# A change to a kernel

A Trainium2 kernel in raw Bass. Each change is traced through the code before it is run; then its result is given, and at the end why.

## The inputs

From the reference program:

~~~python
kernel_name = 'mk_early_fusion_d2_tok_img1024_r4_3d11f0'
~~~

The reference program's inputs, by name, type and shape:

~~~text
x: float32 [16, 3, 128, 128]
txt: float32 [16, 77, 256]
L0_tok_Wp: float32 [256, 768]
L0_tok_b: float32 [256]
L0_attn_Wq: float32 [256, 512]
L0_attn_Wkv: float32 [256, 1024]
L0_attn_Wo: float32 [512, 256]
L0_ffn_w_gate: float32 [256, 8]
L0_ffn_w_gate_up: float32 [8, 256, 2048]
L0_ffn_w_down: float32 [8, 1024, 256]
L1_attn_wq: float32 [256, 256]
L1_attn_wk: float32 [256, 256]
L1_attn_wv: float32 [256, 256]
L1_attn_wo_w: float32 [256, 256]
L1_attn_wo_b: float32 [256]
L1_ffn_attn_mask: bool [1024, 1024]
L1_ffn_Wg: float32 [256, 16]
L1_ffn_Wq: float32 [16, 256, 64]
L1_ffn_bq: float32 [16, 64]
L1_ffn_Wkv: float32 [16, 256, 128]
L1_ffn_bkv: float32 [16, 128]
L1_ffn_Wo: float32 [16, 64, 256]
L1_ffn_bo: float32 [256]
L1_ffn_ln_g: float32 [256]
L1_ffn_ln_b: float32 [256]
~~~

## The kernel

This version passes the check below. Parts that the changes do not touch are left out, as marked.

~~~python
import concourse.bass as bass
from concourse import mybir
from contextlib import ExitStack
IMAGES = 16
PATCHES = 64
TEXT = 77
SEQ = PATCHES + TEXT
D = 256
P = 128
KC = D // P
TILES = -(-IMAGES * SEQ // P)
ROWS = TILES * P
# ... lines 13 to 23 left out
EXPERTS = 8
F = 1024
FK = F // P
SLOT_TILES = 43
SLOTS = SLOT_TILES * P
# ... lines 29 to 39 left out
XT_AT = 536
assert all(((b + 1) * SEQ - 1) // P <= min(b + 2, TILES - 1) for b in range(IMAGES))
assert SLOT_TILES >= (2 * ROWS + EXPERTS * (P - 1)) // P and POS >= SEQ and TILES % (2 * GROUPS) == 0
# ... lines 43 to 62 left out
def fusion_kernel(nc, patches, txt, pos_table, row_vectors, w_tok, w_qkv0, w_o0, w_gate, w_gu, w_down,
# ... lines 64 to 67 left out
    with ctx:
# ... lines 69 to 73 left out
        def over(name, buffer, at, width):
            return nc.alloc_sbuf_tensor_at(name, [P, width], f32, offset=starts[buffer] + 4 * at)[:, :]
# ... lines 76 to 86 left out
        psum = ctx.enter_context(nc.psum_tensor("psum", [P, 8, 512], f32))
# ... lines 88 to 94 left out
        tile_no = const[:, C_TILE:C_TILE + SLOT_TILES]
# ... lines 96 to 109 left out
        big = sb("big", [P, 8 * ROWS])
# ... lines 111 to 115 left out
        moe_tab = sb("moe_tab", [1, 3, SLOT_TILES], i32)
# ... lines 117 to 121 left out
        work = sb("work", [P, 10020])
        def f32r(x):
            return x.bitcast(mybir.dt.float32r)
        sems = {}
        def S(name):
            if name not in sems:
                sems[name] = ctx.enter_context(nc.semaphore(name))
            return sems[name]
        def view(base, at, *shape):
            n = 1
            for x in shape:
                n *= x
            v = base[:, at:at + n]
            if len(shape) == 1:
                return v
            names = "abcd"[:len(shape)]
            return v.rearrange(f"p ({' '.join(names)}) -> p {' '.join(names)}", **dict(zip(names, shape)))
        xn = view(xbuf, 0, 2, D)
        xT = view(xbuf, XT_AT, 2, KC, P)
        wqkv_sb = view(wqkv, 0, KC, 3 * INNER)
        wqkv1_sb = view(wqkv, 0, KC, 3 * D)
        wo1_sb = view(wqkv, KC * 3 * D, KC, D)
        wtok_sb = view(big, 0, PK, D)
# ... lines 145 to 147 left out
        xTh = view(over("xT_high", "xbuf", XT_AT, 2 * D), 0, 2, KC, P)
        x0Tl = view(over("x0T_low", "work", 4400, 2 * D), 0, 2, KC, P)
        w0high = view(over("w0_high", "wexp", 0, KC * 3 * INNER), 0, KC, 3 * INNER)
        w0low = view(over("w0_low", "wexp", KC * 3 * INNER, KC * 3 * INNER), 0, KC, 3 * INNER)
        qkT = view(big, 0, 8, ROWS)
# ... lines 153 to 178 left out
        top2 = view(wqkv, ROUTE + 484, TILES, 2)
        mask = view(wqkv, ROUTE + 520, TILES, EXPERTS)
        MIX = ROUTE + 520 + E8
        lg = view(wqkv, MIX, TILES, EXPERTS)
        first_of = view(wqkv, MIX + E8, 4, EXPERTS)
        lead = view(wqkv, MIX + E8 + 32, 4)
        place8 = view(wqkv, MIX + E8 + 36, 4, EXPERTS)
        at8 = view(wqkv, MIX + E8 + 68, 4, 2, EXPERTS)
        newton = view(wqkv, MIX + E8 + 132, 2, 2)
        nt = view(wqkv, MIX + E8 + 136, EXPERTS)
        endf = view(wqkv, MIX + E8 + 144, EXPERTS)
        startf = view(wqkv, MIX + E8 + 152, EXPERTS)
        shiftf = view(wqkv, MIX + E8 + 160, EXPERTS)
        lastj = view(wqkv, MIX + E8 + 168, 1)
        tiles_i = view(wqkv, MIX + E8 + 170, 2).bitcast(i32)
        odd_i = view(wqkv, MIX + E8 + 172, 2).bitcast(i32)
        assert MIX + E8 + 206 <= KC * 3 * INNER
        cmp = view(work, 2048, EXPERTS, TILES)
        sum8 = view(work, 2048, EXPERTS, EXPERTS)
        jm = view(work, 2240, SLOT_TILES)
        ej = view(work, 2288, SLOT_TILES)
        ej2 = view(work, 2336, SLOT_TILES)
        fromj = view(work, 2384, SLOT_TILES)
        cmpj = view(work, 2432, SLOT_TILES, EXPERTS)
        atj = view(work, 2784, SLOT_TILES, EXPERTS)
        to_ys = view(work, 3136, TILES, 2, EXPERTS)
        xsl = view(work, 9216, 2, ROW)
        gate_of = view(work, 9760, SLOT_TILES)
        xTl = view(over("xT_low", "xbuf", 0, 2 * D), 0, 2, KC, P)
        hidTh = view(over("hidT_high", "work", 7680, 1024), 0, 2, 4, P)
        hidTl = view(over("hidT_low", "work", 0, 1024), 0, 2, 4, P)
        wraw = view(big, 0, EXPW)
        wraw0 = view(wexp, 0, EXPW)
        whigh = over("w_high", "wexp", 0, 2 * EXPW)
        wlow = over("w_low", "big", EXPW, 2 * EXPW)
# ... lines 214 to 219 stand in the diff
        rp = view(work, 544, 2, 3, P)
        ra = view(work, 1312, 2, 2, P)
        rb = view(work, 1824, 2, 2, P)
        qkr = view(work, 2336, 2, 4, P)
        kblk = view(wexp, 0, 2, 2, HG // 2, SEQ)
        quarter = view(wexp, 2256, HG // 2)
        unit_mask = view(wexp, 2264, HG)
        vraw = view(wexp, 4512, 2, 2 * HG * V1)
        vdiag = view(wexp, 5056, 2, 2, HG, V1)
        qblk = view(wexp, 5600, 2, 2, RQ)
        wr = view(wexp, 6016, 2, SEQ)
        wrT = view(wexp, 6298, 2, 2, RQ)
        avr = view(wexp, 6714, 2, HG, DH1)
        mr = view(wexp, 6970, 2)
        rr = view(wexp, 6972, 2)
        a1r = view(wexp, 6974, 2, 2, DH1)
        wts = view(big, 0, 2, 2, HG * SEQ)
        UNIT = 4 * SEQ
        FIRST_AT, LAST_AT = (0, UNIT + 4 * REST), (4 * P, UNIT)
        wT = view(big, 4512, 2, H1, P)
        wTr = view(big, 8608, 2, 2, P)
        q1 = view(work, 3360, 2, 2, P)
        k1 = view(work, 1312, 2, 2, SEQ)
        v1m = view(work, 3924, 2, H1, V1)
        vT = view(work, 0, 4, P)
        strips = ident.rearrange("p (c d) -> p c d", c=4)[:, :, 0:V1]
        a1m = view(work, 5012, 2, H1, DH1)
        max1 = view(work, 6036, 2, 4)
        rs1 = view(work, 6052, H1)
        a1T_in = view(wexp, 7200, TILES, D)
        x3 = view(big, TILES * D, TILES, D)
        stg = view(work, 0, GT, 6)
        mvg = view(work, 40, GT, 2)
        rg = view(work, 56, GT)
        lg3 = view(work, 512, TILES, HF)
        pT = view(work, 800, 3 * P)
        uT = view(work, 1184, 3 * P)
        oT = view(work, 1568, 3 * P)
        m3 = view(work, 1952, 3 * GB)
        sel = view(work, 1980, TILES, HF)
        selb = view(work, 2268, 2, GB, HF)
        sel_all = view(work, 2524, TILES, P)
        hgT = view(big, 2 * TILES * D, KC, HF, POS)
        x3T = view(work, 4828, 2, KC, P)
        wf = view(wexp, 0, 2, KC, 3, 2 * DHF)
        wof = view(wexp, 1536, 2, D)
        bf = view(wexp, 2048, PAIRS, 3)
        hgp = view(wexp, 2072, 2, KC, 2, SEQ)
        qf = view(wexp, 3200, SEQ)
        kf = view(wexp, 3341, SEQ)
        vf = view(wexp, 10500, 2, SEQ)
        ef = view(wexp, 3623, SEQ)
        af = view(wexp, 3764, 2, SEQ)
        mf = view(wexp, 4046, 2)
        rf = view(wexp, 4048, 2)
        aofm = view(wexp, 4052, 2, 2, D)
        aofr = view(wexp, 5076, 2, 2, D)
        o1 = view(big, 0, TILES, D)
        aofl = view(big, 2 * TILES * D, TILES, D)
        ys_slot = tok[:, :, :].bitcast(i32)
        AHEAD = 2
        LASTB = SEQ - (TILES - 1) * GB
        def by_position(rows_d, width):
            return bass.AP(rows_d.tensor, 0, [[width, POS], [SEQ * width, IMAGES], [1, width]])
        A1_CHUNKS = ((0, 2), (2, 6), (6, 12), (12, 18))
        def image_columns(x, c, lo, hi, b):
            return x.rearrange("p c (n i) -> p c n i", i=IMAGES)[:, c, lo:hi, ds(b, 1)].rearrange("p n o -> p (n o)")
        def image_rows(rows_d, lo, hi, b):
# ... lines 288 to 293 stand in the diff
        ADDED = LOW_ADDED + 16 * (TILES // RING)
        TOTALS, PROBS_T, CHOICES = 1, 2, 3
        W0_HIGH, EXP_HEADS = 1, 2
        FILLS, VRAW_ZERO, H_BIAS = 5, 6, 7
        DID = {name: n + 1 for n, name in enumerate((
            "w0low_ready",
            "pads_ready",
            "tables_ready",
            "down0_low",
            "ys_slot_ready",
            "ys_tab_ready",
            "v1_ones",
            "lg3_ready",
            "pr3_ready",
            "oT_ready"))}
        def images_of(t):
            return min(((t + 1) * P - 1) // SEQ, IMAGES - 1) + 1
        def residual_read(b):
            return b - 1 + max(0, (b - 3) // 2)
        def logits_read(b):
            return residual_read(b) + 1
        LASTB0 = IMAGES - 1
        assert TILES == IMAGES + 2 and all(images_of(t) <= t + 1 for t in range(TILES - 2)) and images_of(TILES - 3) < IMAGES
        block = ctx.enter_context(nc.Block())
        @block.sync
        def _(sp):
            sp.dma_start(wtok_sb, w_tok).then_inc(S("pt_ld0"), 16)
            for n in range(IMAGES // 4):
                sp.dma_start(pt_places[n].rearrange("p o k n -> p o (k n)"), patches[2 * n:2 * n + 2, :, :, :].rearrange("o p k n -> p o (k n)")).then_inc(S(f"pt_ld{n}"), 16)
                if n == 0:
                    sp.dma_start(posb, pos_table).then_inc(S("tables_ld"), 16)
                    sp.dma_start(rowv[:, 0, :], row_vectors[:, 0, :]).then_inc(S("tables_ld"), 16)
            def load_group(g, tiles):
                for s in range(2):
                    sp.wait_ge(S(f"tok_st{s}"), 32 * ((tiles + 1 - s) // 2))
                sp.dma_start(h[:, g * GT:(g + 1) * GT, :], h0_d[g * GT * P:(g + 1) * GT * P, :].rearrange("(t p) d -> p t d", p=P)).then_inc(S(f"h_ld{g}"), 16)
# ... lines 330 to 353 left out
            sp.dma_start(wqkv1_sb, w_qkv1).then_inc(S("weights_ld"), 16)
# ... lines 355 to 370 left out
            for j in range(SLOT_TILES):
# ... lines 372 to 419 left out
            for n, (lo, hi) in enumerate(A1_CHUNKS):
# ... lines 421 to 448 left out
                    sp.dma_start(out.rearrange("s b d -> b s d")[SEQ - LASTB:SEQ, :, :], o1[0:LASTB * IMAGES, t, :]).then_inc(S("out_st"), 16)
            sp.wait_ge(S("out_st"), 16 * TILES)
        @block.gpsimd
        def _(pool):
            nc.gpsimd.memset(zeros[:, :], 0.0).then_inc(S("pool_did"), 1)
            nc.gpsimd.memset(ones[:, :], 1.0).then_inc(S("pool_did"), 1)
            nc.gpsimd.memset(minus16[:, :], -16.0).then_inc(S("pool_did"), 1)
            nc.gpsimd.memset(eps[:, :], 1e-5).then_inc(S("pool_did"), 1)
            nc.gpsimd.memset(half[:, :], 0.5).then_inc(S("pool_did"), 1)
            def scatter(t):
                pool.wait_ge(S("slot_ready"), t + 1)
                for k in range(2):
                    nc.gpsimd.indirect_dma_start(xs_d, bass.IndirectOffsetOnAxis(slot[:, t, k:k + 1], 0), xn2_row(t), None).then_inc(S(f"xs_st{t % RING}"), 16)
            for n, (at, w_) in enumerate(((0, w_gu[0, :, 0:2048]), (2048, w_gu[0, :, 2048:4096]), (4096, w_down[0, :, :]))):
                pool.wait_ge(S("v0_ps"), 2 * n + 1)
                nc.gpsimd.dma_start(wraw0[:, at:at + 2048], w_).then_inc(S("wexp_ld"), 16)
            for t in range(TILES):
                scatter(t)
            pool.wait_ge(S("product_ps"), TILES)
            for s in range(2):
                pool.wait_ge(S(f"xsl_ld{s}"), 16)
            load_expert(nc, S, wraw, w_gu, w_down, 1)
            pool.wait_ge(S("wexp_ready"), 1)
            pool.wait_ge(S("dve_did"), DID["down0_low"])
            for e in range(1, EXPERTS):
                at = ((e + 1) % 2) * EXPW
                pool.wait_ge(S("wexp_ld"), 32 * e + 48)
                if e >= 2:
                    done = pool.value_load(end_tab[0:1, e - 2:e - 1], min_val=2, max_val=2 * SLOT_TILES + 2)
                    pool.wait_ge(S("dn_ps"), done)
                    pool.sem_inc(S("passed"), 1)
                nc.gpsimd.tensor_copy(f32r(whigh[:, at:at + EXPW]), wraw).then_inc(S("split"), 1)
                pool.wait_ge(S("split"), e + 3)
                nc.gpsimd.tensor_tensor(f32r(wlow[:, at:at + EXPW]), wraw, whigh[:, at:at + EXPW], ALU.subtract).then_inc(S("wexp_ready"), 1)
                if e + 1 < EXPERTS:
# ... lines 484 to 489 stand in the diff
                    stored = pool.value_load(ys_tab[0:1, k, s:s + 1], min_val=16, max_val=16 * (SLOT_TILES // 2 + 2))
                    pool.wait_ge(S(f"ys_st{s}"), stored)
                    pool.sem_inc(S("passed"), 1)
                for r in range(RING):
                    pool.wait_ge(S(f"xs_st{r}"), LOW_ADDED if k else SCATTERED)
                for t in range(TILES):
                    nc.gpsimd.indirect_dma_start(h[:, t, :], None, ys_d, bass.IndirectOffsetOnAxis(ys_slot[:, t, k:k + 1], 0),
                                                 compute_op=ALU.add).then_inc(S(f"xs_st{t // (TILES // RING)}"), 16)
            pool.wait_ge(S("dve_did"), DID["v1_ones"])
            pool.wait_ge(S("qkT1_ready"), TILES + 2)
            nc.gpsimd.memset(wrT[:, 1, :, :], 0.0)
            nc.gpsimd.memset(vraw, 0.0).then_inc(S("pool_did"), 1)
            def add_bias1(tiles, n):
                return nc.gpsimd.tensor_tensor(h[:, tiles, :], h[:, tiles, :], rowv[:, 1, :].unsqueeze(1).to_broadcast([P, n, D]), ALU.add)
            pool.wait_ge(S("xn1_ready"), TILES)
            with pool.Fori(0, IMAGES // 2) as i:
                for s in range(2):
                    b = 2 * i + s
                    pool.wait_ge(S("sr_ps"), b + 1)
                    nc.gpsimd.tensor_copy(q1[:, s, :, :], qkT1.rearrange("p c (n i) -> p c n i", i=IMAGES)[:, 0:2, 0:P, ds(b, 1)].rearrange("p c n o -> p c (n o)"))
                    for g in range(2):
                        nc.gpsimd.tensor_tensor(kblk[:, s, g, :, :], image_columns(qkT1, 2 + g, 0, SEQ, b).unsqueeze(1).to_broadcast([P, HG // 2, SEQ]),
                                                quarter.unsqueeze(2).to_broadcast([P, HG // 2, SEQ]), ALU.mult)
                    for g in range(2):
                        m = nc.gpsimd.tensor_tensor(qblk[:, s, g, :].rearrange("p (h i) -> p h i", h=HG),
                                                    image_columns(qkT1, g, P, SEQ, b).unsqueeze(1).to_broadcast([P, HG, REST]),
                                                    unit_mask.unsqueeze(2).to_broadcast([P, HG, REST]), ALU.mult)
                    m.then_inc(S("q1_ready"), 1)
                    pool.wait_ge(S(f"v1_ld{s}"), 32 * (i + 1))
                    pool.wait_ge(S("pv1_ps"), b + 1)
                    nc.gpsimd.tensor_tensor(vdiag[:, s, :, :, :], vraw[:, s, :].rearrange("p (g h v) -> p g h v", g=2, h=HG),
                                            restmask.unsqueeze(1).unsqueeze(3).to_broadcast([P, 2, HG, V1]), ALU.mult).then_inc(S("vdiag_ready"), 1)
                    add_bias1(ds(b, 1), 1)
            add_bias1(slice(IMAGES, TILES), TILES - IMAGES).then_inc(S("pool_did"), 1)
            for t in range(TILES):
# ... lines 525 to 537 left out
        def _(act):
# ... lines 539 to 552 left out
            nc.scalar.activation(f32r(w0high), wqkv_sb, ACT.Copy).then_inc(S("act_did"), 1)
# ... lines 554 to 557 left out
            def keep_qkT(t):
                for a in range(2):
                    act.wait_ge(S("qkT_ps"), 2 * t + a + 5)
                    nc.scalar.activation(qkT[:, 4 * a:4 * a + 4, ds(t * P, P)],
                                         psum[:, 6 + a, :].rearrange("p (k n) -> p k n", k=4), ACT.Copy).then_inc(S("qkT_ready"), 1)
            def keep_xT(t, s):
                act.wait_ge(S("xT_ps"), t + 1)
                nc.scalar.activation(f32r(xTh[:, s, :, :]), psum[:, 5, 0:D].rearrange("p (k n) -> p k n", k=KC), ACT.Copy).then_inc(S("xT_ready"), 1)
            def qkv_step(t, s, i, first=False, last=False):
                if not last:
# ... lines 568 to 570 left out
                nc.scalar.activation(vst[:, s, :], psum[:, 4, :], ACT.Copy).then_inc(S("v0_ready"), 1)
# ... lines 572 to 589 left out
            qkv_step(TILES - 1, 1, TILES // 2 - 1, last=True)
# ... lines 591 to 602 left out
            def keep_vs0(b):
# ... lines 604 to 606 left out
                nc.scalar.activation(vs[:, b % 2, :, :, :].rearrange("p c x n -> p c (x n)"), psum[:, 4:8, 0:2 * SEQ], ACT.Copy).then_inc(S("vs0_kept"), 1)
# ... lines 608 to 618 left out
            def keep_x2T(t, bank):
# ... lines 620 to 622 left out
                nc.scalar.activation(xT[:, :, :, :], psum[:, bank, :].rearrange("p (t k n) -> p t k n", t=2, k=KC), ACT.Copy).then_inc(S("rowsT_ready"), 2)
            def split_first(n):
                act.wait_ge(S("wexp_ld"), 16 * 3)
                w = slice(2048 * n, 2048 * n + 2048)
                nc.scalar.activation(f32r(whigh[:, EXPW:][:, w]), wraw0[:, w], ACT.Copy).then_inc(S("split"), 1)
# ... lines 628 to 630 left out
            for b in range(IMAGES):
# ... lines 632 to 637 left out
                if b in (3, 5, 7, 9):
                    lo, hi = (SLOT_TILES * n // 4 for n in ((b - 3) // 2, (b - 1) // 2))
# ... lines 640 to 658 left out
            act.sem_inc(S("rowsT_ready"), 2)
# ... lines 660 to 662 left out
            def keep_xsT(j, s):
                act.wait_ge(S("xsT_ps"), j + 3)
                nc.scalar.activation(f32r(xTh[:, s, :, :]), psum[:, 6, 0:D].rearrange("p (k n) -> p k n", k=KC), ACT.Copy).then_inc(S("xsT_ready"), 1)
# ... lines 666 to 671 left out
            def keep_y(j, s, i):
                act.wait_ge(S("gate_tanh"), j + 1)
                nc.scalar.activation(gate_of[:, j:j + 1], gate_of[:, j:j + 1], ACT.Identity, bias=half[:, :], scale=0.5).then_inc(S("gate_ready"), 1)
                act.wait_ge(S("dn_ps"), 2 * j + 4)
                act.wait_ge(S(f"ys_st{s}"), 16 * (i + 1))
                act.wait_ge(S("gate_ready"), j + 1)
                nc.scalar.activation(yst[:, s, :], psum[:, 7, 0:D], ACT.Copy, scale=gate_of[:, j:j + 1]).then_inc(S("y_ready"), 1)
                act.wait_ge(S("y_ready"), j + 3)
                act.dma_start(ys_d[ds(j * P, P), :], yst[:, s, :]).then_inc(S(f"ys_st{s}"), 16)
            keep_xsT(0, 0)
            keep_xsT(1, 1)
            silu(0, 0)
            silu(1, 1)
            for j in range(SLOT_TILES):
                if j + 1 < SLOT_TILES:
                    silu(2 * j + 2, 0)
                if j + 2 < SLOT_TILES:
                    keep_xsT(j + 2, j % 2)
                if j + 1 < SLOT_TILES:
                    silu(2 * j + 3, 1)
                keep_y(j, j % 2, j // 2)
            for s in range(2):
                act.sem_inc(S(f"v1_st{s}"), 16)
            act.sem_inc(S("qkT1_ready"), 2)
            act.sem_inc(S("v1_ready"), 2)
            def root1(p_):
                act.wait_ge(S("ln_stats"), ROOT_3 + p_ + 1)
                nc.scalar.activation(rstd[:, 2 * p_:2 * p_ + 2], mv[:, 2 * p_:2 * p_ + 2, 1], ACT.Sqrt, bias=eps[:, :]).then_inc(S("ln_root"), 1)
            def norm1(t):
                act.wait_ge(S("scale_ready"), t // 2 + 1)
                if t >= 2:
                    act.wait_ge(S("rowsT_ps"), ROWS_X1 + t + 1)
                nc.scalar.activation(xn[:, t % 2, :], h[:, t, :], ACT.Identity, bias=mv[:, t, 0:1], scale=rstd[:, t:t + 1]).then_inc(S("xn1_ready"), 1)
            def keep_qkT1(t):
                act.wait_ge(S("qkT1_ps"), t + 3)
# ... lines 707 to 718 stand in the diff
                act.wait_ge(S("v1_ready"), t + 3)
                act.dma_start(v1_d[t * P:(t + 1) * P, :], vst1[:, s, :, :].rearrange("p h v -> p (h v)")).then_inc(S(f"v1_st{s}"), 16)
                if t + 2 < TILES:
                    norm1(t + 2)
                if t:
                    keep_qkT1(t - 1)
                if s and t + 4 < TILES:
                    root1((t + 3) // 2)
            root1(0)
            norm1(0)
            norm1(1)
            keep_x1T(0, 0)
            root1(1)
            for t in range(TILES):
                qkv1_step(t)
            keep_qkT1(TILES - 1)
            for s in range(2):
                act.sem_inc(S(f"a1_st{s}"), 16)
                act.sem_inc(S(f"a1r_st{s}"), 32)
            act.sem_inc(S("wT_ready"), 2)
            act.dma_start(ao1_d[IMAGES * SEQ:ROWS, :], zeros[0:ROWS - IMAGES * SEQ, 0:D]).then_inc(S("zero_st"), 16)
            def exp1(b, s, u):
                act.wait_ge(S("s1_read"), 4 * b + u + 3)
                w = wts[:, s, u // 2, (u % 2) * UNIT:(u % 2 + 1) * UNIT]
                nc.scalar.activation(w, w, ACT.Exp, scale=DH1 ** -0.5).then_inc(S("p1_ready"), 1)
            def keep_wT(b, s, n, first=False):
                act.wait_ge(S("wT_ps"), n + 1 if first else 6 * b + n + (n > 0))
                bank = 4 + (n if first else (n == 0) + (n > 0) * n) % 2
                if n < 4:
                    m = nc.scalar.activation(wT[:, s, 4 * n:4 * n + 4, :], psum[:, bank, :].rearrange("p (h i) -> p h i", h=4), ACT.Copy)
                else:
                    m = nc.scalar.activation(wTr[0:RQ, s, :, :], psum[0:RQ, bank, 0:2 * P].rearrange("p (g i) -> p g i", g=2), ACT.Copy)
                m.then_inc(S("wT_ready"), 1)
            def keep_vT(b):
                act.wait_ge(S("wT_ps"), 6 * b + 1)
                nc.scalar.activation(vT, psum[:, 4, :].rearrange("p (c i) -> p c i", c=4), ACT.Copy).then_inc(S("wT_ready"), 1)
            def keep_k1(b, s):
                nc.scalar.activation(k1[:, s, :, :], qkT1.rearrange("p c (n i) -> p c n i", i=IMAGES)[:, 2:4, 0:SEQ, ds(b, 1)].rearrange("p c n o -> p c (n o)"),
                                     ACT.Copy).then_inc(S("k1_ready"), 1)
# ... lines 758 to 763 left out
            def keep_wrT(b):
                act.wait_ge(S("wrT_ps"), b + 1)
                for n, rows in enumerate((P, REST)):
                    m = nc.scalar.activation(wrT[0:rows, n, :, :], psum[0:rows, 7, n * 2 * RQ:(n + 1) * 2 * RQ].rearrange("p (g i) -> p g i", g=2), ACT.Copy)
                m.then_inc(S("wrT_ready"), 1)
            def image1_act(b, s, first=False, last=False):
# ... lines 770 to 779 left out
                if not last:
# ... lines 781 to 783 left out
                if not last:
# ... lines 785 to 792 left out
            image1_act(IMAGES - 1, 1, last=True)
            act.wait_ge(S("wT_ps"), 6 * IMAGES)
            nc.scalar.activation(vT, psum[:, 5, :].rearrange("p (c i) -> p c i", c=4), ACT.Copy).then_inc(S("wT_ready"), 1)
            def keep_a1T(t):
# ... lines 797 to 800 left out
                nc.scalar.activation(xT[:, s, :, :], psum[:, s, 0:D].rearrange("p (k n) -> p k n", k=KC), ACT.Copy).then_inc(S("rowsT_ready"), 1)
# ... lines 802 to 807 left out
            def keep_x3T(t):
# ... lines 809 to 812 left out
                nc.scalar.activation(x3T[:, s, :, :], psum[:, 5 + s, 0:D].rearrange("p (k n) -> p k n", k=KC), ACT.Copy).then_inc(S("xT_ready"), 1)
# ... lines 814 to 826 left out
            with act.Fori(0, TILES // 2) as i:
                for s in range(2):
                    t = 2 * i + s
                    act.wait_ge(S("hg_ps"), t + 5)
                    for k in range(KC):
                        nc.scalar.activation(hgT[:, k, :, ds(t * GB, GB)].rearrange("p h b -> p b h"),
                                             psum[:, s, k * P:(k + 1) * P].rearrange("p (b h) -> p b h", b=GB), ACT.Copy).then_inc(S("hgT_ready"), 1)
# ... lines 834 to 863 left out
        def _(dve):
# ... lines 865 to 876 left out
            def normed(out_, t):
                return nc.vector.tensor_scalar(out_, h[:, t, :], mv[:, t, 0:1], rstd[:, ds(t, 1)], ALU.subtract, ALU.mult)
# ... lines 879 to 899 left out
            step(nc.vector.tensor_tensor(f32r(w0low), wqkv_sb, w0high, ALU.subtract))
            dve.sem_inc(S("dve_did"), 1)
            dve.sem_inc(S("qkn_ready"), 2)
            dve.sem_inc(S("xTl_ready"), 2)
            def low_x0T(t, s):
                dve.wait_ge(S("xT_ready"), t + 3)
                nc.vector.tensor_tensor(f32r(x0Tl[:, s, :, :]), psum[:, 5, 0:D].rearrange("p (k n) -> p k n", k=KC), xTh[:, s, :, :],
                                        ALU.subtract).then_inc(S("xTl_ready"), 1)
# ... lines 908 to 976 left out
            def choose(t, n=2, ks=(0, 1)):
# ... lines 978 to 989 left out
                step(nc.vector.scalar_tensor_tensor(out=row_mean(t), in0=top2[:, rows, 0], scalar=-1.0, in1=top2[:, rows, 1], op0=ALU.mult, op1=ALU.subtract))
# ... lines 991 to 1075 left out
            step(nc.vector.tensor_tensor(startf, endf, nt, ALU.subtract))
            step(nc.vector.tensor_scalar(lastj, endf[:, EXPERTS - 1:EXPERTS], -1.0, None, ALU.add))
            step(nc.vector.tensor_scalar(jm, tile_no, lastj, None, ALU.min))
            over_j = jm.unsqueeze(2).to_broadcast([P, SLOT_TILES, EXPERTS])
            step(nc.vector.tensor_tensor(cmpj, over_j, endf.unsqueeze(1).to_broadcast([P, SLOT_TILES, EXPERTS]), ALU.is_ge))
            step(nc.vector.tensor_reduce(ej, cmpj, X, ALU.add))
            step(nc.vector.tensor_scalar(moe_tab[:, 0, :], ej[0:1, :], 1.0, None, ALU.add))
            step(nc.vector.tensor_tensor(atj, cmpj, nt.unsqueeze(1).to_broadcast([P, SLOT_TILES, EXPERTS]), ALU.mult))
            step(nc.vector.tensor_reduce(fromj, atj, X, ALU.add))
            step(nc.vector.tensor_tensor(fromj, jm, fromj, ALU.subtract))
# ... lines 1086 to 1092 left out
            def low_first(n):
                dve.wait_ge(S("split"), n + 1)
                w = slice(2048 * n, 2048 * n + 2048)
                return nc.vector.tensor_tensor(f32r(wlow[:, EXPW:][:, w]), wraw0[:, w], whigh[:, EXPW:][:, w], ALU.subtract)
            low_first(0)
            low_first(1).then_inc(S("wexp_ready"), 1)
            dve.sem_inc(S("hid_ready"), 2)
            dve.sem_inc(S("hidT_ready"), 2)
            def low_xT(j, s):
                dve.wait_ge(S("xsT_ready"), j + 3)
                nc.vector.tensor_tensor(f32r(xTl[:, s, :, :]), psum[:, 6, 0:D].rearrange("p (k n) -> p k n", k=KC), xTh[:, s, :, :],
                                        ALU.subtract).then_inc(S("xTl_ready"), 1)
# ... lines 1105 to 1108 left out
            def keep_hidT(n, s):
# ... lines 1110 to 1113 left out
                nc.vector.tensor_tensor(f32r(hidTl[:, s, :, :]), t_, hidTh[:, s, :, :], ALU.subtract).then_inc(S("hidT_ready"), 1)
# ... lines 1115 to 1117 left out
            step(nc.vector.scalar_tensor_tensor(out=shiftf, in0=startf, scalar=float(P), in1=region, op0=ALU.mult, op1=ALU.subtract))
# ... lines 1119 to 1126 left out
            for s, sign in enumerate((ALU.add, ALU.subtract)):
# ... lines 1128 to 1135 left out
            for j in range(1, SLOT_TILES):
                if j + 1 < SLOT_TILES:
                    low_xT(j + 1, (j + 1) % 2)
                hidden(2 * j + 1, 1)
                keep_hidT(2 * j, 0)
                if j + 1 < SLOT_TILES:
                    hidden(2 * j + 2, 0)
                keep_hidT(2 * j + 1, 1)
            def combine_tile(t):
                dve.wait_ge(S(f"xs_st{t // (TILES // RING)}"), ADDED)
                nc.vector.bn_stats(st6[:, t, :], h[:, t, :]).then_inc(S("combined"), 1)
            def stats1(p_):
                dve.wait_ge(S("combined"), 2 * p_ + 2)
                for t in range(2 * p_, 2 * p_ + 2):
                    m = nc.vector.bn_aggr(mv[:, t, :], st6[:, t, :])
                m.then_inc(S("ln_stats"), 1)
            def scale1(p_):
                rows = slice(2 * p_, 2 * p_ + 2)
                dve.wait_ge(S("ln_root"), ROOT_3 + p_ + 1)
                step(nc.vector.reciprocal(rstd[:, rows], rstd[:, rows]))
                nc.vector.scalar_tensor_tensor(out=mv[:, rows, 0], in0=mv[:, rows, 0], scalar=-1.0, in1=rstd[:, rows],
                                               op0=ALU.mult, op1=ALU.mult).then_inc(S("scale_ready"), 1)
            dve.wait_ge(S("h2_ld"), 32 * TILES)
            combine_tile(0)
            combine_tile(1)
            stats1(0)
            dve.wait_ge(S("dn_ps"), 2 * SLOT_TILES + 2)
            for s in range(2):
                m = nc.vector.memset(vst1[:, s, :, DH1:V1], 1.0)
            step(m)
            step(nc.vector.tensor_tensor(quarter, headmask[:, 0:HG // 2], headmask[:, HG // 2:HG], ALU.add))
            step(nc.vector.tensor_scalar(unit_mask.rearrange("p (u a h) -> p u a h", u=2, a=2), headmask.rearrange("p (a u h) -> p u a h", a=2, u=2),
                                         -(DH1 ** -0.5), None, ALU.mult))
            dve.sem_inc(S("dve_did"), 1)
            dve.sem_inc(S("qkr_ready"), 2)
            combine_tile(2)
# ... lines 1172 to 1177 stand in the diff
                dve.wait_ge(S(f"rp_ld{s}"), 16 * (i + 1))
                dve.wait_ge(S("qkr_ready"), t + 2)
                qk = psum[:, 2 * s, :].rearrange("p (a e n) -> p a e n", a=2, e=2)
                nc.vector.tensor_tensor(ra, qk, rp[:, s, 0:2, :].unsqueeze(1).to_broadcast([P, 2, 2, P]), ALU.mult)
                step(nc.vector.tensor_tensor(rb, qk, rp[:, s, 1:3, :].unsqueeze(1).to_broadcast([P, 2, 2, P]), ALU.mult))
                dve.wait_ge(S("qkT1_ps"), t + 1)
# ... lines 1184 to 1189 stand in the diff
                if t % 2 == 0 and t + 2 < TILES:
# ... lines 1191 to 1196 stand in the diff
            dve.sem_inc(S("a1_ready"), 1)
            def less_max(b, s, u):
                base = 2 * (u % 2)
                dve.wait_ge(S("s1_ps"), 4 * b + u + 1)
                sc = psum[:, base:base + 2, 0:2 * SEQ].rearrange("p a (h j) -> p a h j", j=SEQ)
                best = max1[:, u % 2, :]
                step(nc.vector.tensor_reduce(best.rearrange("p (a h) -> p a h", a=2), sc, X, ALU.max))
                for at, lo, n in ((FIRST_AT[u % 2], 0, P), (LAST_AT[u % 2], P, REST)):
                    m = nc.vector.tensor_tensor(wts[:, s, u // 2, at:at + 4 * n].rearrange("p (a h j) -> p a h j", a=2, h=2), sc[:, :, :, lo:lo + n],
                                                best.rearrange("p (a h) -> p a h", a=2).unsqueeze(3).to_broadcast([P, 2, 2, n]), ALU.subtract)
                m.then_inc(S("s1_read"), 1)
            def max_rest(b):
                dve.wait_ge(S("sr_ps"), b + 3)
                nc.vector.tensor_reduce(mr[0:RQ, :], psum[0:RQ, 7, 0:2 * SEQ].rearrange("p (g j) -> p g j", g=2), X, ALU.min).then_inc(S("mr_ready"), 1)
            def divide_main(b, s, turn):
                dve.wait_ge(S("pv1_ps"), b + 3)
                dve.wait_ge(S(f"a1_st{s}"), 16 * (turn + 1))
                pv = psum[:, 6, 0:H1 * V1].rearrange("p (h v) -> p h v", v=V1)
                step(nc.vector.reciprocal(rs1, pv[:, :, DH1]))
                nc.vector.tensor_tensor(a1m[:, s, :, :], pv[:, :, 0:DH1], rs1.unsqueeze(2).to_broadcast([P, H1, DH1]), ALU.mult).then_inc(S("a1_ready"), 1)
            def divide_rest(b, s, turn):
                dve.wait_ge(S("avr_ps"), b + 1)
                dve.wait_ge(S(f"a1r_st{s}"), 32 * (turn + 1))
                step(nc.vector.reciprocal(rr[0:RQ, :], rr[0:RQ, :]))
                for g in range(2):
                    m = nc.vector.scalar_tensor_tensor(out=avr[0:RQ, g, :, :], in0=psum[0:RQ, 7, g * P:(g + 1) * P].rearrange("p (h v) -> p h v", h=HG),
                                                       scalar=rr[0:RQ, g:g + 1], in1=restmask[0:RQ, :].unsqueeze(2).to_broadcast([RQ, HG, DH1]),
                                                       op0=ALU.mult, op1=ALU.mult)
                step(m)
                nc.vector.tensor_reduce(a1r[0:RQ, s, :, :], avr[0:RQ, :, :, :].rearrange("p g h v -> p g v h"), X, ALU.add).then_inc(S("a1r_ready"), 1)
            def image1_dve(b, s, turn, first=False, last=False):
                less_max(b, s, 2)
                less_max(b, s, 3)
                max_rest(b)
                if not first:
                    divide_main(b - 1, 1 - s, turn if s else turn - 1)
                if not last:
# ... lines 1234 to 1244 left out
            image1_dve(IMAGES - 1, 1, IMAGES // 2 - 1, last=True)
# ... lines 1246 to 1275 left out
            step(nc.vector.tensor_tensor(lg3, lg3, over16(rstd[:, :]), ALU.subtract))
# ... lines 1277 to 1283 left out
            for rows, lo, n in ((P, 0, 2), (32, 2, 1)):
# ... lines 1285 to 1288 left out
                over = best.unsqueeze(2).to_broadcast([rows, nb, IMAGES])
# ... lines 1290 to 1292 left out
                step(nc.vector.tensor_tensor(part(pT), part(pT), over, ALU.is_equal))
# ... lines 1294 to 1297 left out
                step(nc.vector.tensor_tensor(part(oT), images, over, ALU.is_equal))
# ... lines 1299 to 1342 left out
            def add_out_bias(p_):
                s = p_ % 2
                dve.wait_ge(S(f"aof_st{s}"), 32 * (p_ // 2 + 1))
                for n, (o_, rows, bank) in enumerate(((aofm, P, 4), (aofr, REST, 6))):
# ... lines 1347 to 1385 left out
        def _(pe):
# ... lines 1387 to 1409 left out
            def qkv_tile(t, s, first=False, last=False):
                pe.wait_ge(S("xTl_ready"), t + 3)
                if first:
                    pe.wait_ge(S("dve_did"), DID["w0low_ready"])
                if not last:
                    xT_tile(t + 1, 1 - s)
                pe.wait_ge(S("qkn_ready"), t + 1)
                for a, bank in ((0, 2 * s), (1, 2 * s + 1), (2, 4)):
                    if a == 2:
                        pe.wait_ge(S("v0_ready"), t + 1)
                    for k in range(KC):
                        for n, (x_, w_) in enumerate(((xTh, w0high), (x0Tl, w0high), (xTh, w0low))):
                            m = nc.tensor.matmul(psum[:, bank, :], f32r(x_[:, s, k, :]), f32r(w_[:, k, a * 512:(a + 1) * 512]),
# ... lines 1423 to 1431 left out
            qkv_tile(TILES - 1, 1, last=True)
# ... lines 1433 to 1489 left out
            def gate_pair(t, bank, at=D):
                pe.wait_ge(S("rowsT_ready"), ROWS_X2 + t + 2)
                for x in range(2):
                    for k in range(KC):
                        m = nc.tensor.matmul(psum[:, bank, at + x * EXPERTS:at + (x + 1) * EXPERTS], xT[:, x, k, :], wgate_sb[:, k, :], start=(k == 0), stop=(k == KC - 1))
# ... lines 1495 to 1545 left out
            def xsT_tile(j, s, i):
                pe.wait_ge(S(f"xsl_ld{s}"), 16 * (i + 1))
                pe.wait_ge(S("xTl_ready"), TILES + j + 2)
# ... lines 1549 to 1551 left out
            def gu_half(n, s, half, at):
                pe.wait_ge(S("hid_ready"), n + 1)
                for a in range(2):
                    for k in range(KC):
                        for n, (x_, w_) in enumerate(((xTh, whigh), (xTl, whigh), (xTh, wlow))):
                            m = nc.tensor.matmul(psum[:, 2 * half + a, :], f32r(x_[:, s, k, :]), f32r(w_[:, ds(at + k * 2 * F + a * F + half * 512, 512)]),
# ... lines 1558 to 1565 left out
            def down_half(n, half, at):
                pe.wait_ge(S("hidT_ready"), n + 3)
                for k in range(4):
                    for n, (x_, w_) in enumerate(((hidTh, whigh), (hidTl, whigh), (hidTh, wlow))):
                        m = nc.tensor.matmul(psum[:, 7, 0:D], f32r(x_[:, half, k, :]), f32r(w_[:, ds(at + KC * 2 * F + (4 * half + k) * D, D)]),
# ... lines 1571 to 1576 left out
            def expert_tile(j, s, i, ready, before, at, nxt=True, carry=True):
                pe.wait_ge(S("wexp_ready"), ready)
                pe.sem_inc(S("passed"), 1)
                pe.wait_ge(S("xTl_ready"), TILES + j + 3)
# ... lines 1581 to 1588 left out
                gu_half(2 * j + 1, s, 1, at)
                following = (expert_of(j + 1), place_of(j + 1)) if nxt and carry else None
                hidT_half(2 * j, 0)
                down_half(2 * j - 1, 1, before)
                return following
            pe.wait_ge(S("dve_did"), DID["tables_ready"])
            xsT_tile(0, 0, 0)
            xsT_tile(1, 1, 0)
            ready, first = expert_of(0), place_of(0)
            pe.wait_ge(S("xTl_ready"), TILES + 3)
            pe.wait_ge(S("wexp_ready"), ready)
            gu_half(0, 0, 0, first)
            gu_half(1, 0, 1, first)
            hidT_half(0, 0)
            LASTJ = SLOT_TILES - 1
            before, ready, at = first, expert_of(1), place_of(1)
            for j in range(1, SLOT_TILES):
                following = expert_tile(j, j % 2, (j + 1) // 2, ready, before, at, nxt=j < LASTJ)
                if following:
                    before, (ready, at) = at, following
            hidT_half(2 * LASTJ + 1, 1)
            pe.wait_ge(S("y_ready"), LASTJ + 2)
            down_half(2 * LASTJ, 0, at)
            down_half(2 * LASTJ + 1, 1, at)
            pe.wait_ge(S("weights_ld"), 16 * 5)
            pe.sem_inc(S("qkT1_ps"), 2)
            def qkT1_tile(t, s):
                pe.wait_ge(S("qkr_ready"), t + 3)
                pe.wait_ge(S("qkT1_ready"), t + 2)
                for k in range(4):
                    m = nc.tensor.transpose(psum[:, 6, k * P:(k + 1) * P], qkr[:, s, k, :], ident)
                m.then_inc(S("qkT1_ps"), 1)
            def x1T_tile(t, s):
                pe.wait_ge(S("xn1_ready"), t + 1)
                pe.wait_ge(S("rowsT_ready"), ROWS_X1 + t + 2)
                for k in range(KC):
# ... lines 1625 to 1639 stand in the diff
            qkv1_tile(0, 0, first=True)
            with pe.Fori(0, TILES // 2 - 1) as i:
                qkv1_tile(2 * i + 1, 1)
                qkv1_tile(2 * i + 2, 0)
            qkv1_tile(TILES - 1, 1, last=True)
            qkT1_tile(TILES - 1, 1)
            pe.sem_inc(S("pv1_ps"), 2)
            pe.sem_inc(S("sr_ps"), 2)
            def scores1(b, s, u):
                if u == 0:
                    pe.wait_ge(S("q1_ready"), b + 1)
                pe.wait_ge(S("s1_read"), 4 * b + u + 1)
                for r in range(2):
                    half = slice(64 * r, 64 * r + 64)
                    m = nc.tensor.matmul(psum[:, 2 * (u % 2) + r, 0:2 * SEQ], q1[half, s, u // 2, :],
                                         kblk[half, s, u // 2, 2 * (u % 2):2 * (u % 2) + 2, :].rearrange("p h j -> p (h j)"), start=True, stop=True)
                m.then_inc(S("s1_ps"), 1)
            def transpose1(b, s, n, first=False):
                if n < 4:
                    pe.wait_ge(S("p1_ready"), 4 * b + n + 1)
                pe.wait_ge(S("wT_ready"), n + 1 if first else 6 * b + n + (n > 0))
                bank = 4 + (n if first else (n == 0) + (n > 0) * n) % 2
                if n < 4:
                    for hd in range(4):
                        at = FIRST_AT[n % 2] + hd * P
                        m = nc.tensor.transpose(psum[:, bank, hd * P:(hd + 1) * P], wts[:, s, n // 2, at:at + P], ident)
                else:
                    for g in range(2):
                        m = nc.tensor.transpose(psum[0:RQ, bank, g * P:(g + 1) * P], wts[:, s, g, LAST_AT[0]:LAST_AT[0] + RQ], ident)
                m.then_inc(S("wT_ps"), 1)
            def values1(s, bank):
                for hd in range(H1):
                    c, quad = hd % 4, hd // 4
                    m = nc.tensor.matmul(psum[KR * c:KR * c + V1, bank, quad * P:(quad + 1) * P], v1m[:, s, hd, :], wT[:, s, hd, :], start=True, stop=True)
                m.then_inc(S("wT_ps"), 1)
# ... lines 1675 to 1690 left out
            def transpose_rest(b):
                pe.wait_ge(S("wr_ready"), b + 1)
                for n, (rows, lo) in enumerate(((P, 0), (REST, P))):
# ... lines 1694 to 1696 left out
            def values_rest(b, s):
                pe.wait_ge(S("wrT_ready"), b + 1)
                last = vraw[:, s, :].rearrange("p (h v) -> p h v", h=H1)
                for n, v_ in enumerate((v1m[:, s, :, :], last)):
# ... lines 1701 to 1704 left out
            def image1(b, s, turn, first=False, last=False):
# ... lines 1706 to 1716 left out
                if not last:
# ... lines 1718 to 1731 left out
            image1(IMAGES - 1, 1, IMAGES // 2 - 1, last=True)
# ... lines 1733 to 1737 left out
            def a1T_tile(t):
                s = t % 2
                for n, (lo, hi) in enumerate(A1_CHUNKS):
                    if t == lo:
                        pe.wait_ge(S(f"aT_ld{n}"), 16)
                if t >= 2:
                    pe.wait_ge(S("rowsT_ready"), ROWS_A1 + t + 1)
# ... lines 1745 to 1747 left out
            def o1_tile(t):
                pe.wait_ge(S("rowsT_ready"), ROWS_A1 + t + 3)
                if t >= 3:
                    pe.wait_ge(S("residual_ready"), t - 2)
                for k in range(KC):
                    m = nc.tensor.matmul(psum[:, 2 + t % 3, 0:D], xT[:, t % 2, k, :], wo1_sb[:, k, :], start=(k == 0), stop=(k == KC - 1))
# ... lines 1754 to 1779 left out
            for n, cols in enumerate((P, P, 32)):
# ... lines 1781 to 1783 left out
            for n, rows in enumerate((P, P, 32)):
# ... lines 1785 to 1836 left out
def shape_constants():
# ... lines 1838 to 1845 left out
    c[:, C_TILE:C_TILE + SLOT_TILES] = np.arange(SLOT_TILES)
# ... lines 1847 to 1907 left out
~~~

## The check

Each version is built for the chip and then run in the instruction-level simulator with its race detector on. The run must end, and the outputs must be finite and agree with the reference within bounds. A version can fail by a data race, a semaphore race, a deadlock, NaN or inf, wrong values, a read of memory that it has not written, or a refusal by the build. The simulator fills memory that was never written with NaN and refuses most reads of bytes that still belong to an earlier tile. The race detector takes semaphore waits and drains, with what follows from them, as order. Queue order serves between TensorE's matmuls and transposes, except in the row-tile case below; on another engine it does not order a compute instruction's write after an earlier compute instruction's read, whatever the distance. It also counts as data races, when nothing orders them, two engines on one PSUM bank and 32-partition quadrant, reads included; two matmuls from different row tiles of one tiling mode into one bank and quadrant; and two Pool instructions in which different Q7 cores both read or both write the same 16 partitions, the cores being counted from each operand's start partition. A wait on an engine's compute instruction covers its earlier compute instructions. Most reads of SBUF or PSUM bytes last written under another tensor's name are refused, padding included.

## Change 1, to the kernel above

~~~diff
--- before.py
+++ after.py
@@ -214,6 +214,9 @@
         sil = view(work, 5632, 2, 512)
         hid = view(work, 6656, 2, 512)
         yst = view(work, 8704, 2, D)
+        w1high = view(over("w1_high", "big", 0, KC * 3 * D), 0, KC, 3 * D)
+        w1low = view(over("w1_low", "big", KC * 3 * D, KC * 3 * D), 0, KC, 3 * D)
+        x1Tl = view(over("x1T_low", "work", 5120, 2 * D), 0, 2, KC, P)
         h0_img = h0_d[0:IMAGES * SEQ, :].rearrange("(b n) d -> b n d", n=SEQ)
         qkT1 = view(big, 2 * TILES * D, 4, ROWS)
         vst1 = view(work, 0, 2, H1, V1)
@@ -288,6 +291,7 @@
             return rows_d.rearrange("(n i) c -> n i c", i=IMAGES)[lo:hi, ds(b, 1), :]
         ROWS_X2, ROWS_X1, ROWS_A1 = (TILES * n for n in range(3))
         PRODUCT_O1 = TILES
+        X1_LOW = TILES + SLOT_TILES + 2
         ROOT_3, ROOT_4, ROOT_5 = GROUPS, GROUPS + TILES // 2, GROUPS + TILES
         SCATTERED = 32 * (TILES // RING)
         LOW_ADDED = SCATTERED + 16 * (TILES // RING)
@@ -484,6 +488,9 @@
                     pool.wait_ge(S("wexp_ready"), e + 1)
                     load_expert(nc, S, wraw, w_gu, w_down, e + 1)
             pool.wait_ge(S("h2_ld"), 32 * TILES)
+            nc.gpsimd.tensor_copy(f32r(w1high), wqkv1_sb).then_inc(S("split"), 1)
+            pool.wait_ge(S("split"), EXPERTS + 3)
+            nc.gpsimd.tensor_tensor(f32r(w1low), wqkv1_sb, w1high, ALU.subtract).then_inc(S("wexp_ready"), 1)
             pool.wait_ge(S("dve_did"), DID["ys_tab_ready"])
             for k in range(2):
                 for s in range(2):
@@ -707,12 +714,14 @@
                 nc.scalar.activation(qkT1[:, :, ds(t * P, P)], psum[:, 6, :].rearrange("p (k n) -> p k n", k=4), ACT.Copy).then_inc(S("qkT1_ready"), 1)
             def keep_x1T(t, s):
                 act.wait_ge(S("rowsT_ps"), ROWS_X1 + t + 3)
-                nc.scalar.activation(xT[:, s, :, :], psum[:, 5, 0:D].rearrange("p (k n) -> p k n", k=KC), ACT.Copy).then_inc(S("rowsT_ready"), 1)
+                nc.scalar.activation(f32r(xTh[:, s, :, :]), psum[:, 5, 0:D].rearrange("p (k n) -> p k n", k=KC), ACT.Copy).then_inc(S("rowsT_ready"), 1)
             def qkv1_step(t):
                 s = t % 2
-                act.wait_ge(S("qkv1_ps"), t + 1)
+                if t:
+                    act.wait_ge(S("qkv1_ps"), t)
                 if t + 1 < TILES:
                     keep_x1T(t + 1, 1 - s)
+                act.wait_ge(S("qkv1_ps"), t + 1)
                 act.wait_ge(S(f"v1_st{s}"), 16 * (t // 2 + 1))
                 act.wait_ge(S("dve_did"), DID["v1_ones"])
                 nc.scalar.activation(vst1[:, s, :, 0:DH1], psum[:, 2 * s + 1, 0:D].rearrange("p (h v) -> p h v", h=H1), ACT.Copy).then_inc(S("v1_ready"), 1)
@@ -1172,6 +1181,10 @@
             scale1(0)
             combine_tile(3)
             stats1(1)
+            def low_x1T(t):
+                dve.wait_ge(S("rowsT_ready"), ROWS_X1 + t + 3)
+                nc.vector.tensor_tensor(f32r(x1Tl[:, t % 2, :, :]), psum[:, 5, 0:D].rearrange("p (k n) -> p k n", k=KC), xTh[:, t % 2, :, :],
+                                        ALU.subtract).then_inc(S("xTl_ready"), 1)
             def rope_step(t):
                 s, i = t % 2, t // 2
                 dve.wait_ge(S("qkv1_ps"), t + 1)
@@ -1184,6 +1197,7 @@
                 o_ = qkr[:, s, :, :].rearrange("p (a e) n -> p a e n", a=2)
                 step(nc.vector.tensor_tensor(o_[:, :, 0, :], ra[:, :, 0, :], ra[:, :, 1, :], ALU.subtract))
                 nc.vector.tensor_tensor(o_[:, :, 1, :], rb[:, :, 0, :], rb[:, :, 1, :], ALU.add).then_inc(S("qkr_ready"), 1)
+            low_x1T(0)
             for t in range(TILES):
                 if t + 4 < TILES:
                     combine_tile(t + 4)
@@ -1191,6 +1205,8 @@
                     scale1(t // 2 + 1)
                 if t % 2 and t + 4 < TILES:
                     stats1((t + 3) // 2)
+                if t + 1 < TILES:
+                    low_x1T(t + 1)
                 rope_step(t)
             dve.sem_inc(S("s1_read"), 2)
             dve.sem_inc(S("a1r_ready"), 1)
@@ -1625,15 +1641,19 @@
                     m = nc.tensor.transpose(psum[:, 5, k * P:(k + 1) * P], xn[:, s, k * P:(k + 1) * P], ident)
                 m.then_inc(S("rowsT_ps"), 1)
             def qkv1_tile(t, s, first=False, last=False):
-                pe.wait_ge(S("rowsT_ready"), ROWS_X1 + t + 3)
+                pe.wait_ge(S("xTl_ready"), X1_LOW + t + 1)
+                if first:
+                    pe.wait_ge(S("wexp_ready"), EXPERTS + 1)
+                if not last:
+                    x1T_tile(t + 1, 1 - s)
                 pe.wait_ge(S("qkr_ready"), t + 1)
                 pe.wait_ge(S("v1_ready"), t + 1)
                 for a, n in ((0, 512), (1, D)):
                     for k in range(KC):
-                        m = nc.tensor.matmul(psum[:, 2 * s + a, 0:n], xT[:, s, k, :], wqkv1_sb[:, k, a * 512:a * 512 + n], start=(k == 0), stop=(k == KC - 1))
+                        for i_, (x_, w_) in enumerate(((xTh, w1high), (x1Tl, w1high), (xTh, w1low))):
+                            m = nc.tensor.matmul(psum[:, 2 * s + a, 0:n], f32r(x_[:, s, k, :]), f32r(w_[:, k, a * 512:a * 512 + n]),
+                                                 start=(k == 0 and i_ == 0), stop=(k == KC - 1 and i_ == 2))
                 m.then_inc(S("qkv1_ps"), 1)
-                if not last:
-                    x1T_tile(t + 1, 1 - s)
                 if not first:
                     qkT1_tile(t - 1, 1 - s)
             x1T_tile(0, 0)
~~~

### Trace

**Step 1. Hunks in order.**
- New views: `w1high` (name `w1_high`) at big 0, 1536 floats. `w1low` at big 1536, 1536 floats. `x1Tl` at work 5120, 512 floats.
- `X1_LOW = TILES + SLOT_TILES + 2` = 18+43+2 = 63.
- Pool: after `h2_ld`, a copy to `w1high` incrementing `split`, a wait at 11, then a subtract to `w1low` incrementing `wexp_ready`.
- ACT: `keep_x1T` writes `xTh` instead of `xT`. `qkv1_step` waits `qkv1_ps` at t, keeps tile t+1, then waits at t+1.
- DVE: `low_x1T(t)` reads bank 5 and `xTh`, writes `x1Tl`, increments `xTl_ready`. It is called at 0 and then at t+1.
- PE: `qkv1_tile` waits `xTl_ready` and, on the first tile, `wexp_ready` 9. It transposes t+1 before the matmuls and runs three f32r products per k.

**Step 2. Counts of `split` and `wexp_ready`.**
The loop waits `split` at `e + 3`, so e=1 needs 4: three increments from ACT and one from Pool. After e=7 the value is 10, and the new copy makes 11 = `EXPERTS + 3`.
`wexp_ready` gets 1 from `low_first(1)` and 7 from Pool, so 8. The new subtract makes 9 = `EXPERTS + 1`. The counts agree.

**Step 3. Count of `xTl_ready`.**
`sem_inc 2`, 18 from `low_x0T` and 43 from `low_xT` give 63. The MoE wait `TILES + j + 3` at j=42 is 63. `low_x1T(0)` makes 64, and `X1_LOW + 0 + 1` is 64. Tile 17 needs 81, after the eighteenth call. These agree.

**Step 4. Bank 5 with three engines.**
PE transposes t+1 into bank 5 only after `xTl_ready` shows `low_x1T(t)` finished. DVE itself waited `rowsT_ready` 18+t+3, which is `keep_x1T(t)`. ACT's keep of t+1 waits `rowsT_ps` 18+t+4, the new transpose. At t=0, 8 and 17 this gives PE, ACT, DVE, PE in turn. No collision arises here. The matmul banks 2s and 2s+1 stay guarded by `qkr_ready` and `v1_ready`, both placed before the matmuls.

**Step 5. Reuse of `xTh` and `x1Tl`.**
Slot (t+1)%2 was last read by PE at tile t-1. Its next writers, ACT and then DVE, follow the transpose of t+1, which PE issues after those matmuls. The Trainium skill's TensorE page says matmuls complete in program order, so that transpose's increment covers them. DVE's own read of `xTh` for t-1 precedes PE's wait in tile t-1. `x1Tl` covers work 5120..5632. It ends where `sil` begins and starts above `qkr` (2336..3360). It overlaps the later `a1m`, written after `pv1_ps` `b + 3`, hence after the qkv1 matmuls. `low_x1T(0)` follows the DVE wait `dn_ps` 88. Closed as far as the printed views reach.

**Step 6. Is there a cycle?**
Trip 0: ACT `norm1(0)`, PE transpose 0, ACT keep 0, DVE `low_x1T(0)`, then ACT `root1(1)` and DVE `scale1(1)`. PE tile 0 transposes 1, needing `norm1(1)`, already done. ACT's step 0 skips the wait at t=0, so it can keep tile 1 and DVE can run `low_x1T(1)`.
Trip 8: `scale1(5)` needs `root1(5)` from ACT step 7, whose `stats1(5)` ran in DVE iteration 7. PE tile 8 needs `low_x1T(8)` from iteration 7 and `xn1_ready` 10 from step 7.
Trip 17: no transpose and no low call. No cycle is found.

**Step 7. Operand legality.**
Pool touches SBUF only. The DVE subtract has one PSUM input. PE outputs are 512 and 256 fp32 in one bank, with start on the first and stop on the last of six products. All three operands of each product were written through f32r views. Nothing is refused.

**Step 8. Where `w1high` lands.**
`wraw = view(big, 0, EXPW)` covers big 0..6144 (EXPW is 3·2048), so both new weights lie on top of `wraw`. `wlow` starts at 6144, so PE's expert reads are clear of them. `wts` overwrites big 0..4512 only after `s1_ps`, behind all qkv1 matmuls.
Who last read `wraw`? For e=7 it is `tensor_tensor(f32r(wlow...), wraw, whigh..., ALU.subtract).then_inc(S("wexp_ready"), 1)`, reaching 8. Inside the loop `pool.wait_ge(S("wexp_ready"), e + 1)` guards the refill, but only for `e + 1 < EXPERTS`. At e=7 it is skipped. What follows is `pool.wait_ge(S("h2_ld"), 32 * TILES)` and then the write of big 0..1536.
Pool queue order does not order a write after an earlier read under the check. The later `split` wait comes after that write and concerns the new copy. Could `h2_ld` carry the order? Its issuer is in left-out lines. It would help if its loads were issued after progress, PE's for one, that had waited for `wexp_ready` 8. Nothing printed shows that.

**Step 9. Who fills `wqkv1_sb` before Pool reads it?**
`sp.dma_start(wqkv1_sb, w_qkv1).then_inc(S("weights_ld"), 16)`. Before the change the printed reader was PE, behind `pe.wait_ge(S("weights_ld"), 16 * 5)`. The new first readers are Pool's copy and subtract. Pool has no printed wait on `weights_ld`. PE's wait stands after the last `down_half`, and Pool does not wait on anything after it before the copy.
Does `h2_ld` stand in for it? Those increments belong to other DMAs. The Trainium skill's DMA page says completion is not first-in first-out per issuing engine, and that only the full count shows all of a DMA's data landed. So even with `h2_ld` issued later on the same queue, the weight load may be unordered with Pool's read, unless left-out lines of the sync engine order it. PE's `wexp_ready` 9 orders PE behind Pool, not Pool behind the load.

**Step 10. Weighing.**
The psum rotation, counts and progress hold. Two accesses are left open on the same new Pool instruction: its read of `wqkv1_sb` against the loading DMA, and its write over `wraw` against the expert 7 subtract. Either would be reported as a data race. The load is probably long finished in time, so values would likely be right and only the detector would object. Left-out sync lines could supply both orders, which limits confidence. The forecast is a data race at Pool's copy into `w1high`.

Verdict before the run: it fails with a data race (chance of passing: 27 in 100).

### Result

The version failed with a data race.

~~~text
RaceCondition: Single-core race (core 0)
WRITE(w1_high_58) without proper synchronization with prior op READ(big) which is Pool instruction #77, but this WRITE is only synchronized with Pool instructions through #76.
Prior Instruction I-1490 :  PL TensorTensor wait:S[split]>=10 out=[dt.float32r@w_low_57_set:[[12288, 128], [1, 6144]]] in=[dt.float32@big_set:[[18432, 128], [1, 6144]], dt.float32@w_high_56_set:[[12288, 128], [1, 6144]]] op=AluOpType.subtract  update:S[wexp_ready]++1
Current Instruction I-1492 :  PL TensorCopy wait:S[h2_ld]>=576 out=[dt.float32r@w1_high_58_set:[[1536, 128], [1, 1536]]] in=[dt.float32@wqkv_set:[[3072, 128], [1, 1536]]]  update:S[split]++1
~~~

## Trying a fix

Step 8 found this: Pool instruction #77 is I-1490, the expert 7 subtract still reading big, while I-1492 writes w1_high after only h2_ld>=576. A repair needs a Pool wait on wexp_ready at EXPERTS; step 9's unguarded wqkv read needs weights_ld at 80.

~~~diff
--- before.py
+++ after.py
@@ -489,4 +489,6 @@
                     load_expert(nc, S, wraw, w_gu, w_down, e + 1)
             pool.wait_ge(S("h2_ld"), 32 * TILES)
+            pool.wait_ge(S("wexp_ready"), EXPERTS)
+            pool.wait_ge(S("weights_ld"), 16 * 5)
             nc.gpsimd.tensor_copy(f32r(w1high), wqkv1_sb).then_inc(S("split"), 1)
             pool.wait_ge(S("split"), EXPERTS + 3)
~~~

Eight increments of `wexp_ready` precede the new wait, one from DVE and seven from Pool, so it ends after the expert 7 subtract and before the ninth. `weights_ld` at 80 is the count PE already uses. The risk is a fifth weight load that left-out SP lines hold behind later Pool work, which would deadlock; it is likely issued earlier. A hidden conflict over `x1T_low` in `work` is also possible. A pass is more likely. Chance of passing: 76 in 100.

The patched version passed the check.

The run, on the simulator and not on a chip, confirms the two waits together. The wait on `wexp_ready` cures the fault the check named. The try's "A repair needs a Pool wait on wexp_ready at EXPERTS" is too strict: any order behind that subtract, such as a drain, would serve. As the next section argues, a chip likely keeps this order without the wait, so there it probably only quiets the check. That the read "needs weights_ld at 80" is not shown: it guesses that left-out lines leave the load unordered, so it may be more order than needed. The f32r split is kept whole, but Pool's copy now waits for both counts.

## Why change 1 failed

The rule is the check's: outside TensorE, queue order does not order a compute instruction's write after an earlier compute instruction's read. Before the change no printed Pool write to `wraw` stood directly behind the loop, so the last trip could skip its completion wait.

On a chip the race is likely harmless (not run). Both operands span 128 partitions from 0, so core k reads and later writes the same partitions. The Trainium skill's GPSIMD page says a core starts the next instruction once it finishes its share, and its TensorE page calls each Q7 strictly first-in first-out. Only the checker objects.

The trace in hindsight. The forecast was right, and step 8 decided it.

Step 4 is false in "At t=0, 8 and 17 this gives PE, ACT, DVE, PE in turn". At t=17 `if not last` skips the transpose, so the turn ends with DVE.

Step 7 is false in "All three operands of each product". A product has two operands, and the three products per k draw on four tensors, all written through f32r views.

Step 10's "Either would be reported as a data race" is not borne out for the read of `wqkv1_sb`. The message names only the write over `big`, and the patched version adds both waits at once, so its pass does not show whether left-out lines already ordered the load. Step 9 rested on those lines and said so.

The pass also settles the doubts over bank 5, the counts, `x1Tl` and a cycle, for the simulator only.

To carry over. When a write is added behind a loop over memory that the loop's instructions read, check whether the loop's last trip skips its completion wait. Under this check a compute instruction's write needs an order, such as a wait, that covers the last compute instruction that read, even on the same queue, TensorE's excepted.
